# A change to a kernel

A Trainium2 kernel in Tile for eight cores. Each change is traced through the code before it is run; then its result is given, and at the end why.

## The inputs

From the reference program:

~~~python
kernel_name = 'mk_seq_preln_d1_jaxref_r4_8b9ab8'
~~~

The reference program's inputs, by name, type and shape, before any split over the cores:

~~~text
L0_attn_x: bfloat16 [2, 1024, 512]
L0_attn_Wq: bfloat16 [512, 64]
L0_attn_Wk: bfloat16 [512, 64]
L0_attn_Wv: bfloat16 [512, 128]
L0_attn_Wo: bfloat16 [128, 512]
L0_attn_Wb: bfloat16 [512, 64]
L0_attn_bb: bfloat16 [64]
L0_attn_Wd: bfloat16 [512, 64]
L0_attn_bd: bfloat16 [64]
L0_ffn_w1: bfloat16 [1408, 512]
L0_ffn_w2: bfloat16 [1408, 512]
L0_ffn_w3: bfloat16 [512, 1408]
~~~

## The kernel

This version passes the check below.

~~~python
import numpy as np
import ml_dtypes
from concourse import mybir
import concourse.bass as bass
from concourse.libnrt import PhysicalAddress, get_dma_mask_from_physical, logical_to_physical_core_id
A = mybir.AluOpType
F = mybir.ActivationFunctionType
ET = mybir.EngineType
BF = mybir.dt.bfloat16
F32 = mybir.dt.float32
F16 = mybir.dt.float16
I16 = mybir.dt.int16
U16 = mybir.dt.uint16
ALL8 = ("core_a", "core_b", "hbm")
EPS_LN = 1e-5
EPS_Q = 1e-8
NW = 1408 * 512
LEV = [64, 32, 16, 8, 4]
NLEV = len(LEV)
NCOL = 9
def input_shard_spec():
    return {
        "L0_attn_x": ("core_a", ("core_b", "hbm"), None),
        "L0_ffn_w1": (ALL8, None),
        "L0_ffn_w2": (ALL8, None),
        "L0_ffn_w3": (ALL8, None),
    }
def _tables():
    C = 128
    r = np.arange(C)[:, None]
    t = np.arange(C)[None, :]
    M = np.zeros((C, NCOL + 1, C), np.float32)
    M[:, 0] = -1.0 * (r <= t)
    for i, b in enumerate(LEV):
        mid = t // (2 * b) * 2 * b + b
        M[:, 1 + i] = -1.0 * np.where(t < mid, (r > t) & (r < mid), (r >= mid) & (r <= t))
    for j in range(3):
        M[:, 6 + j] = -1.0 * ((r <= t) & (r > 4 * (t // 4) + j))
    M[:, 9] = -1.0 * (r > t)
    mask = np.zeros((C, 3, C), np.float32)
    s = np.arange(C)[:, None]
    mask[:, 0] = (s // 4 == t // 4) & (s <= t)
    for i, b in ((1, 4), (2, 8)):
        mask[:, i] = (s // (2 * b) == t // (2 * b)) & (s % (2 * b) < b) & (t % (2 * b) >= b)
    return M.reshape(C, -1), mask.reshape(C, -1)
def kernel(tc, ins, outs):
    nc = tc.nc
    out = outs[0]
    G8 = [list(range(8))]
    x = ins["L0_attn_x"]
    M_np, mask_np = _tables()
    mt_d = nc.inline_tensor(M_np.astype(np.float16), name="mt")
    mk_d = nc.inline_tensor(mask_np.astype(np.float16), name="mk")
    id_d = nc.inline_tensor(np.eye(128, dtype=np.float32).astype(ml_dtypes.bfloat16), name="ident")
    cm_np = np.zeros((8, 128, 5), np.float32)
    for c in range(8):
        m = [1.0 if j < c % 4 else 0.0 for j in range(3)]
        cm_np[c, :] = [1 - m[1], 1 - m[2], m[0], m[1], m[2]]
    cm_d = nc.inline_tensor(cm_np, name="coremask")
    v, s, pe, gp, sy = nc.vector, nc.scalar, nc.tensor, nc.gpsimd, nc.sync
    with tc.sbuf_pool(name="sb", bufs=1) as sb, tc.psum_pool(name="ps", bufs=1) as ps:
        def T(shape, dt, name):
            return sb.tile(shape, dt, name=name)
        def P(tag, shape=None, dt=F32, name=None):
            return ps.tile(shape or [128, 512], dt, name=name or tag, tag=tag)
        MP = [(0, 2), (2, 6), (6, 11)]
        KP = [(0, 6), (6, 11)]
        gall = T([128, 8, 4], F32, "gall")
        sall = T([128, 8, 130], BF, "sall")
        w12all = [T([128, 8, (b - a) * 128], BF, f"w12all{i}") for i, (a, b) in enumerate(MP)]
        w3all = [T([128, 8, (b - a) * 64], BF, f"w3all{i}") for i, (a, b) in enumerate(KP)]
        land = [T([128, 8, 512], BF, "land0"), T([128, 8, 256], BF, "land1"), T([128, 8, 256], BF, "land2")]
        shared = [gall, sall] + w12all + w3all + land
        with tc.collective(replica_groups=G8, shared_outs=[t[:] for t in shared], sems=13) as cc, \
                tc.manual_schedule(engines={ET.PE, ET.Activation, ET.DVE, ET.SP, ET.Pool}):
            sem = iter(cc.sems)
            def bcast(dst, src):
                h = next(sem)
                inc = cc.remote_dma_broadcast_einops(dst[:], src, remote_sem=h, repeat="R p f -> S p R f")
                cc.wait_inc(h, inc, acquire=[dst[:]])
            s.preload_act_table_set("natural_log_exp_and_others")
            x_sb = T([128, 2, 512], BF, "x_sb")
            W3 = T([128, 3, 4, 64], BF, "W3")
            Wv = T([128, 4, 128], BF, "Wv")
            Wq = T([128, 4, 64], BF, "Wq")
            stage = T([128, 4, 64], BF, "stage_wb")
            v4 = lambda nm: ins[nm][:, :].rearrange("(p a) k -> p a k", a=4)
            w12 = [T([88, 2, 512], BF, f"w{i}s") for i in (1, 2)]
            w3s = T([64, 1408], BF, "w3s")
            Mt = T([128, 1280], F16, "Mt")
            mk = T([128, 384], F16, "mk")
            wo = T([128, 512], BF, "wo")
            cm = T([128, 5], F32, "cm")
            ident = T([128, 128], BF, "ident_sb")
            bb = T([128, 128], BF, "bb")
            bdc = T([128, 1], BF, "bdc")
            sy.dma_start(out=x_sb[:, 0, :], in_=x[0, 0:128, :])
            sy.dma_start(out=x_sb[:, 1, :], in_=x[0, 128:256, :])
            sy.dma_start(out=stage[:], in_=v4("L0_attn_Wb"))
            sy.dma_start(out=W3[:, 1], in_=v4("L0_attn_Wd"))
            sy.dma_start(out=W3[:, 2], in_=v4("L0_attn_Wk"))
            sy.dma_start(out=w12[0][:], in_=ins["L0_ffn_w1"][:, :].rearrange("(j p) d -> p j d", j=2))
            sy.dma_start(out=Mt[:, 1152:1280], in_=mt_d[:, 1152:1280])
            sy.dma_start(out=Wv[:], in_=v4("L0_attn_Wv"))
            sy.dma_start(out=w12[1][:], in_=ins["L0_ffn_w2"][:, :].rearrange("(j p) d -> p j d", j=2))
            sy.dma_start(out=w3s[:], in_=ins["L0_ffn_w3"][:, :])
            sy.dma_start(out=Mt[:, 0:1152], in_=mt_d[:, 0:1152])
            sy.dma_start(out=Wq[:], in_=v4("L0_attn_Wq"))
            sy.dma_start(out=wo[:], in_=ins["L0_attn_Wo"][:, :])
            pid_sp = sy.partition_id()
            sy.dma_start(out=cm[:], in_=cm_d[bass.ds(pid_sp, 1), :, :].rearrange("o p f -> (o p) f"))
            gp.dma_start(out=ident[:], in_=id_d[:, :])
            for i, nm in enumerate(("L0_attn_bb", "L0_attn_bd")):
                gp.dma_start(out=bb[:, i * 64:(i + 1) * 64], in_=ins[nm][:].rearrange("(o k) -> o k", o=1).to_broadcast([128, 64]))
            ones = T([128, 128], BF, "ones")
            gp.memset(ones[:], 1.0)
            onesf = T([128, 128], F32, "onesf")
            gp.memset(onesf[:], 1.0)
            neg = T([128, 128], F16, "neg")
            gp.memset(neg[:], -1.0)
            for c in range(2):
                gp.dma_start(out=bdc[c * 64:(c + 1) * 64, :], in_=ins["L0_attn_bd"][:].rearrange("(k o) -> k o", o=1))
            kz = T([128, 516], BF, "kz")
            gp.memset(kz[:], 0.0)
            tl = T([128, 2], F32, "tl")
            gp.memset(tl[:], 1.0)
            dmy = T([128, 128], BF, "dmy")
            v.memset(dmy[:], 0.0)
            epst = T([128, 1], F32, "epst")
            v.memset(epst[:], EPS_LN)
            gpart = T([128, 4], F32, "gpart")
            v.memset(gpart[:], 0.0)
            s_send = T([128, 130], BF, "s_send")
            v.memset(s_send[:, 128:130], 0.0)
            pid_v = v.partition_id()
            base_v = (pid_v // 4) * 4
            s.activation(W3[:, 0], stage[:], F.Copy, scale=-1.0)
            def fill(dst, n):
                for _ in range(n):
                    pe.matmul(dst[:, 0:128], lhsT=dmy[:], rhs=dmy[:], start=True, stop=True)
            fill(P("b4", name="DM"), 35)
            def stats(src, tag):
                st = T([128, 6], F32, "st" + tag)
                v.bn_stats(st[:], src)
                mv = T([128, 2], F32, "mv" + tag)
                return lambda: (v.bn_aggr(mv[:], st[:]), mv)[1]
            rs, sd, dg, dr = {}, {}, {}, {}
            def rstd(c, mv):
                lv = T([128, 1], F32, f"lv{c}")
                s.activation(lv[:], mv[:, 1:2], F.Ln, bias=epst[:])
                rs[c], sd[c] = T([128, 1], F32, f"rs{c}"), T([128, 1], F32, f"sd{c}")
                dg[c], dr[c] = T([128, 128], BF, f"dg{c}"), T([128, 128], F32, f"dr{c}")
                s.activation(sd[c][:], lv[:], F.Exp, scale=0.5)
                s.activation(rs[c][:], lv[:], F.Exp, scale=-0.5)
                gp.tensor_scalar(out=dr[c][:], in0=ident[:], scalar1=rs[c][:], scalar2=None, op0=A.mult)
            def diag(c):
                v.tensor_scalar(out=dg[c][:], in0=ident[:], scalar1=sd[c][:], scalar2=None, op0=A.mult)
            xT = T([128, 4, 256], BF, "xT")
            xc = T([128, 2, 512], BF, "xc")
            tpx = [P("b3", [128, 4, 128], BF, "tpx0"), P("b7", [128, 4, 128], BF, "tpx1")]
            TM = [P(f"b{c}", name=f"TM{c}") for c in range(2)]
            KM = P("b4", name="KM")
            V = P("b2", name="V")
            def xpose(c):
                for a in range(4):
                    pe.transpose(tpx[c][:, a, :], xc[:, c, :].rearrange("p (d a) -> p a d", a=4)[:, a, :], ident[:])
            def proj(c):
                cs = slice(c * 128, (c + 1) * 128)
                for a in range(4):
                    pe.matmul(TM[c][:, 0:192], lhsT=xT[:, a, cs], rhs=W3[:, :, a, :], start=(a == 0), stop=False)
                pe.matmul(TM[c][:, 0:128], lhsT=dg[c][:], rhs=bb[:], start=False, stop=True)
            def projv(c):
                cs = slice(c * 128, (c + 1) * 128)
                for a in range(4):
                    pe.matmul(V[:, c * 128:(c + 1) * 128], lhsT=xT[:, a, cs], rhs=Wv[:, a, :], start=(a == 0), stop=(a == 3))
            def projk(c, g, w):
                cs = slice(c * 128, (c + 1) * 128)
                o = (KM if g else V)[c * 64:(c + 1) * 64, g * 128:(g + 1) * 128]
                for a in range(4):
                    pe.matmul(o, lhsT=w[:, a, :], rhs=xT[:, a, cs], start=(a == 0), stop=(a == 3))
            ab = T([88, 2, 1024], BF, "ab")
            ab3 = T([64, 1408], BF, "ab3")
            def absw(dst, src):
                v.tensor_scalar(out=dst.bitcast(U16), in0=src.bitcast(U16), scalar1=0x7FFF, scalar2=None, op0=A.bitwise_and)
            raw12 = T([128, 1408], BF, "raw12")
            tpw = {}
            def wpose(i, mm=(0, 11)):
                if i < 2:
                    tp = tpw[i] = P(f"b{5 + i}", [128, 4, 176], BF, f"tpw{i}")
                    for k in range(4):
                        for j in range(2):
                            pe.transpose(tp[:, k, j * 88:(j + 1) * 88], w12[i][:, j, k * 128:(k + 1) * 128], ident[0:88, 0:88])
                else:
                    if 2 not in tpw:
                        tpw[2] = P("b6", [128, 11, 64], BF, "tpw3")
                    tp = tpw[2]
                    for m in range(*mm):
                        pe.transpose(tp[:, m, :], w3s[:, m:1408:11], ident[0:64, 0:64])
            def wevac(i, p, f):
                a, b = MP[p]
                o = raw12[:, a * 128:b * 128].rearrange("p (q m w k) -> p w k q m", q=16, w=2, k=4)[:, i]
                f(o, tpw[i][:].rearrange("p k (q m) -> p k q m", m=11)[:, :, :, a:b])
            e = T([128, 2, 128], F32, "e")
            u = T([128, 2, 128], F32, "u")
            l = T([128, 2, 128], F32, "l")
            L = T([128, 2, 64], F16, "L")
            Lf = L[:].rearrange("p c k -> p (c k)")
            dtm = T([128, 2, 64], F32, "dtm")
            dk = T([128, 2, 64], F32, "dk")
            vsb = T([128, 2, 128], BF, "vsb")
            ek = T([128, 128], F32, "ek")
            uk = T([128, 128], F32, "uk")
            lk = T([128, 128], F32, "lk")
            zt = T([128, 2, 64], F32, "zt")
            rk = T([128, 128], F32, "rk")
            dt = T([128, 128], F32, "dt")
            nm = T([128, 1], F32, "nm")
            def sp_u(dst, src):
                v.tensor_scalar(out=dst, in0=src, scalar1=1e18, scalar2=1.0, op0=A.min, op1=A.add)
            def sp_L(c):
                v.tensor_tensor(out=L[:, c], in0=zt[:, c], in1=l[:, c, 0:64], op=A.max)
            def sp_d(c):
                v.scalar_tensor_tensor(out=dtm[:, c], in0=TM[c][:, 64:128], scalar=rs[c][:], in1=l[:, c, 64:128], op0=A.mult, op1=A.max)
            def sp_z(c):
                v.tensor_scalar(out=zt[:, c], in0=TM[c][:, 0:64], scalar1=rs[c][:], scalar2=6.0e4, op0=A.mult, op1=A.min)
            GP = None
            def magsum(i):
                src, n, k1 = (ab[:, i], 88, 8) if i < 2 else (ab3, 64, 11)
                for k in range(k1):
                    pe.matmul(GP[:, i:i + 1], lhsT=src[:, k * 128:(k + 1) * 128], rhs=ones[0:n, 0:1], start=(k == 0), stop=(k == k1 - 1))
            mv0 = stats(x_sb[:, 0], "a0")()
            v.tensor_scalar(out=nm[:], in0=mv0[:, 0:1], scalar1=-1.0, scalar2=None, op0=A.mult)
            s.activation(xc[:, 0], x_sb[:, 0], F.Identity, bias=nm[:])
            xpose(0)
            mv1 = stats(x_sb[:, 1], "a1")()
            v.tensor_scalar(out=xc[:, 1], in0=x_sb[:, 1], scalar1=mv1[:, 0:1], scalar2=None, op0=A.subtract)
            v.tensor_scalar(out=bb[:, 0:64], in0=bb[:, 0:64], scalar1=-1.0, scalar2=None, op0=A.mult)
            rstd(0, mv0)
            rstd(1, mv1)
            bdf = T([128, 1], F32, "bdf")
            gp.tensor_copy(bdf[:], bdc[:])
            gp.dma_start(out=mk[:], in_=mk_d[:, :])
            xpose(1)
            v.tensor_copy(xT[:, :, 0:128], tpx[0][:])
            diag(0)
            v.tensor_copy(xT[:, :, 128:256], tpx[1][:])
            diag(1)
            proj(0)
            proj(1)
            s.activation(e[:, 0], TM[0][:, 0:128], F.Exp, scale=rs[0][:])
            s.activation(e[:, 1], TM[1][:, 0:128], F.Exp, scale=rs[1][:])
            wpose(0)
            wevac(0, 0, s.copy)
            sp_z(0)
            sp_u(u[:, 0], e[:, 0])
            sp_u(u[:, 1], e[:, 1])
            sp_z(1)
            s.activation(l[:, 0], u[:, 0], F.Ln)
            s.activation(l[:, 1], u[:, 1], F.Ln)
            wevac(0, 1, s.copy)
            projv(0)
            projv(1)
            for c in range(2):
                pe.matmul(V[c * 64:(c + 1) * 64, 256:384], lhsT=onesf[:, 0:64], rhs=dr[c][:], start=True, stop=True)
            for c in range(2):
                projk(c, 2, W3[:, 1])
            s.copy(rk[:], V[:, 256:384])
            sp_L(0)
            sp_L(1)
            for c in range(2):
                s.activation(vsb[:, c], V[:, c * 128:(c + 1) * 128], F.Copy, scale=rs[c][:])
            wevac(0, 2, s.copy)
            GP = P("b3", name="GP")
            sp_d(0)
            sp_d(1)
            for c in range(2):
                v.scalar_tensor_tensor(out=dk[:, c], in0=TM[c][:, 128:192], scalar=rs[c][:], in1=dtm[:, c], op0=A.mult, op1=A.mult)
            v.tensor_tensor(out=dt[:], in0=KM[:, 256:384], in1=rk[:], op=A.mult)
            absw(ab[:, 0], w12[0][:].rearrange("p j d -> p (j d)"))
            s.activation(ek[:], dt[:], F.Exp, bias=bdf[:])
            sfx = Mt[:, 1152:1280]
            SU = P("b7", name="SU")
            pe.matmul(SU[:, 64:128], lhsT=sfx, rhs=L[:, 1, :], start=True, stop=True)
            pe.matmul(SU[:, 128:192], lhsT=sfx, rhs=L[:, 0, :], start=True, stop=True)
            pe.matmul(SU[:, 0:64], lhsT=sfx, rhs=L[:, 0, :], start=True, stop=False)
            pe.matmul(SU[:, 0:64], lhsT=neg[:], rhs=L[:, 1, :], start=False, stop=True)
            for h in range(2):
                hs = slice(h * 64, h * 64 + 64)
                pe.matmul(SU[hs, 192:193], lhsT=L[:, 0, :], rhs=neg[:, 0:1], start=True, stop=False)
                pe.matmul(SU[hs, 192:193], lhsT=L[:, 1, :], rhs=neg[:, 0:1], start=False, stop=True)
            pe.matmul(SU[64:128, 193:194], lhsT=L[:, 0, :], rhs=neg[:, 0:1], start=True, stop=True)
            wpose(1)
            absw(ab[:, 1], w12[1][:].rearrange("p j d -> p (j d)"))
            sp_u(uk[:], ek[:])
            absw(ab3[:], w3s[:])
            for i in range(3):
                magsum(i)
            v.tensor_copy(gpart[:, 0:3], GP[:, 0:3])
            bcast(gall, gpart[:])
            es = T([128, 192], F32, "es")
            s.activation(es[:], SU[:, 0:192], F.Exp)
            s.activation(s_send[:, 128:129], SU[:, 192:193], F.Exp)
            s.activation(tl[64:128, 0:1], SU[64:128, 193:194], F.Exp)
            s.activation(lk[:], uk[:], F.Ln)
            for p in range(3):
                wevac(1, p, s.copy)
            for c in range(2):
                projk(c, 1, W3[:, 2])
            DA = P("b5", name="DA")
            pe.matmul(DA[:], lhsT=Lf, rhs=Mt[:, 512:1024], start=True, stop=True)
            ks = T([128, 192], BF, "ks")
            v.tensor_tensor(out=ks[:, 0:128], in0=es[:, 0:128], in1=dk[:].rearrange("p c k -> p (c k)"), op=A.mult)
            v.tensor_tensor(out=ks[:, 128:192], in0=es[:, 128:192], in1=dk[:, 0], op=A.mult)
            dkm = T([128, 128], F32, "dkm")
            dkb = T([128, 128], BF, "dkb")
            v.scalar_tensor_tensor(out=dkm[:], in0=dt[:], scalar=bdf[:], in1=lk[:], op0=A.add, op1=A.max)
            v.tensor_tensor(out=dkm[:], in0=dkm[:], in1=rk[:], op=A.mult)
            E = T([128, NCOL, 128], BF, "E")
            Ef = E[:].rearrange("p n t -> p (n t)")
            s.activation(Ef[:, 512:1024], DA[:], F.Exp)
            wom = T([128, 1], F32, "wom")
            woj = T([128, 512], BF, "woj")
            woc = T([128, 512], BF, "woc")
            s.activation(woj[:], wo[:], F.Copy, scale=1.0 / 512, accum_out=wom[:])
            ST = P("b1", name="ST")
            for h in range(2):
                hs = slice(h * 64, h * 64 + 64)
                for c in range(2):
                    pe.matmul(ST[hs, 0:128], lhsT=ks[:, c * 64:(c + 1) * 64], rhs=vsb[:, c, :], start=(c == 0), stop=(c == 1))
            pe.matmul(ST[64:128, 128:256], lhsT=ks[:, 128:192], rhs=vsb[:, 0, :], start=True, stop=True)
            for c in range(2):
                projk(c, 0, Wq)
            GD = P("b7", name="GD")
            GA = GD[:, 0:32]
            pe.matmul(GA, lhsT=onesf[:], rhs=gall[:].rearrange("p r f -> p (r f)"), start=True, stop=True)
            pe.matmul(GD[:, 128:256], lhsT=Lf, rhs=Mt[:, 1024:1152], start=True, stop=True)
            DB = P("b0", name="DB")
            pe.matmul(DB[:], lhsT=Lf, rhs=Mt[:, 0:512], start=True, stop=True)
            qb = T([128, 128], BF, "qb")
            v.tensor_copy(s_send[:, 0:128], ST[:, 0:128])
            v.tensor_tensor(out=qb[:], in0=V[:, 0:128], in1=rk[:], op=A.mult)
            bcast(sall, s_send[:])
            v.tensor_tensor(out=dkb[:], in0=KM[:, 128:256], in1=dkm[:], op=A.mult)
            wpose(2)
            gam = T([128, 4], F32, "gam")
            inv = T([128, 4], F32, "inv")
            v.tensor_reduce(out=gam[:], in_=GA.rearrange("p (r f) -> p f r", r=8), axis=mybir.AxisListType.X, op=A.add)
            v.tensor_copy(kz[:].rearrange("p (j s) -> p j s", s=129)[:, :, 0:128:4], dkb[:].rearrange("p (t j) -> p j t", j=4))
            s.activation(Ef[:, 1024:1152], GD[:, 128:256], F.Exp)
            s.activation(Ef[:, 0:512], DB[:], F.Exp)
            raw3 = T([128, 704], BF, "raw3")
            SC, OT, Y = {}, {}, {}
            for c in range(2):
                SC[c] = P("b3" if c else "b5", name=f"SC{c}")
            Q = T([128, NCOL, 128], BF, "Q")
            K = T([128, NLEV, 128], BF, "K")
            def qmul(a, b):
                v.tensor_tensor(out=Q[:, a:b], in0=E[:, a:b], in1=qb[:].unsqueeze(1).to_broadcast([128, b - a, 128]), op=A.mult)
            def kmul(a, b):
                v.tensor_tensor(out=K[:, a:b], in0=E[:, 1 + a:1 + b], in1=dkb[:].unsqueeze(1).to_broadcast([128, b - a, 128]), op=A.mult)
            cp = T([128, 3], F32, "cp")
            gp.tensor_scalar(out=cp[:], in0=cm[:, 2:5], scalar1=tl[:, 0:1], scalar2=None, op0=A.mult)
            v.tensor_scalar(out=inv[:], in0=gam[:], scalar1=1.0 / NW, scalar2=EPS_Q, op0=A.mult, op1=A.add)
            gp.tensor_tensor(out=Q[:, 8], in0=E[:, 8], in1=qb[:], op=A.mult)
            qmul(4, 8)
            v.reciprocal(inv[:], inv[:])
            kmul(3, 5)
            qmul(1, 4)
            gp.tensor_tensor(out=Q[:, 0], in0=E[:, 0], in1=qb[:], op=A.mult)
            kmul(0, 3)
            q12 = T([128, 176, 2, 4], I16, "q12")
            q3 = T([128, 704], I16, "q3")
            s12 = T([128, 1408], BF, "s12")
            s3 = T([128, 704], BF, "s3")
            r12 = raw12[:].rearrange("p (i w k) -> p i w k", w=2, k=4)
            q12f = q12[:].rearrange("p i w k -> p (i w k)")
            am = T([128, 2, 512], BF, "am")
            def score_a():
                for j in range(4):
                    for c in range(2):
                        rows = slice(c * 64, (c + 1) * 64)
                        rhs = qb[rows, :] if j == 3 else Q[rows, 6 + j, :]
                        pe.matmul(SC[c][:, 0:128], lhsT=kz[rows, j * 128:(j + 1) * 128], rhs=rhs, start=(j == 0), stop=(j == 3))
                for i, li in ((1, 4), (2, 3)):
                    for c in range(2):
                        rows = slice(c * 64, (c + 1) * 64)
                        pe.matmul(SC[c][:, i * 128:(i + 1) * 128], lhsT=K[rows, li, :], rhs=Q[rows, 1 + li, :], start=True, stop=True)
            def score_b(c):
                rows = slice(c * 64, (c + 1) * 64)
                S = SC[c]
                for li in range(3):
                    b = LEV[li]
                    for p0 in range(0, 128, 2 * b):
                        pe.matmul(S[p0:p0 + b, 384 + p0 + b:384 + p0 + 2 * b], lhsT=K[rows, li, p0:p0 + b], rhs=Q[rows, 1 + li, p0 + b:p0 + 2 * b], start=True, stop=True)
            def attend(c, lo, hi):
                o = OT[c][:, 0:128]
                for i in range(lo, hi):
                    pe.matmul(o, lhsT=vsb[:, c, :], rhs=am[:, c, i * 128:(i + 1) * 128], start=(i == 0), stop=False)
            Qw = T([128, 3, 128], BF, "Qw")
            def incoming(c):
                rows = slice(c * 64, (c + 1) * 64)
                o = OT[c][:, 0:128]
                for j in (2, 1, 0):
                    pe.matmul(o, lhsT=Sl[rows, j, :], rhs=Qw[rows, j], start=False, stop=(j == 0))
            oT = T([128, 256], BF, "oT")
            yT = T([128, 2, 4, 128], BF, "yT")
            sq = T([128, 2, 4, 128], BF, "sq")
            rb = T([128, 2, 128], F32, "rb")
            rl = T([128, 2, 128], F32, "rl")
            x2T = T([128, 2, 4, 128], BF, "x2T")
            ysb = T([128, 2, 512], F32, "ysb")
            YT, SS = {}, {}
            def centred_x(c, h):
                b = (("b5", "b6") if c else ("b4", "b1"))[h]
                YT.setdefault(c, {})[h] = P(b, [128, 2, 128], F32, f"YT{c}{b}")
                for a in (2 * h, 2 * h + 1):
                    pe.matmul(YT[c][a // 2][:, a % 2], lhsT=xc[:, c, a * 128:(a + 1) * 128], rhs=ident[:], start=(a % 2 == 0), stop=False)
            def centred_o(c):
                for a in range(4):
                    pe.matmul(YT[c][a // 2][:, a % 2], lhsT=woc[:, a * 128:(a + 1) * 128], rhs=oT[:, c * 128:(c + 1) * 128], start=False, stop=(a % 2 == 1))
            def sq_out(c, h):
                s.activation(sq[:, c, 2 * h:2 * h + 2], YT[c][h][:], F.Square)
                v.tensor_copy(yT[:, c, 2 - 2 * h:4 - 2 * h], YT[c][1 - h][:])
            def sumsq(c):
                SS[c] = P("b3", [128, 128], F32, f"SS{c}")
                for a in range(4):
                    pe.matmul(SS[c][:], lhsT=ones[:], rhs=sq[:, c, a], start=(a == 0), stop=(a == 3))
            def rstd_y(c):
                s.activation(rl[:, c], SS[c][:], F.Ln, scale=1.0 / 512, bias=epst[:])
                s.activation(rb[:, c], rl[:, c], F.Exp, scale=-0.5)
            def scale_y(c):
                v.tensor_tensor(out=x2T[:, c], in0=yT[:, c], in1=rb[:, c].unsqueeze(1).to_broadcast([128, 4, 128]), op=A.mult)
            def rows_x(c):
                Y[c] = P("b7", name=f"Y{c}")
                pe.matmul(Y[c][:], lhsT=ident[:], rhs=x_sb[:, c, :], start=True, stop=False)
            def rows_o(c):
                pe.matmul(Y[c][:], lhsT=oT[:, c * 128:(c + 1) * 128], rhs=wo[:], start=False, stop=True)
            def quant_v(p):
                a, b = MP[p][0] * 16, MP[p][1] * 16
                for w in range(2):
                    v.tensor_scalar(out=q12[:, a:b, w, :], in0=r12[:, a:b, w, :], scalar1=inv[:, w:w + 1], scalar2=1.0, op0=A.mult, op1=A.min)
                quant_b(p)
            def quant_a(p):
                a, b = MP[p][0] * 16, MP[p][1] * 16
                for w in range(2):
                    s.activation(q12[:, a:b, w, :], r12[:, a:b, w, :], F.Copy, scale=inv[:, w:w + 1])
            def quant_b(p):
                a, b = MP[p][0] * 128, MP[p][1] * 128
                v.tensor_scalar(out=s12[:, a:b], in0=q12f[:, a:b], scalar1=1.0, scalar2=-1.0, op0=A.min, op1=A.max)
                bcast(w12all[p], s12[:, a:b])
            quant_a(0)
            S0 = T([128, 128], BF, "S0")
            s.copy(S0[64:128], ST[64:128, 128:256])
            s.copy(raw3[:], tpw[2][:].rearrange("p m h -> p (m h)"))
            rows_x(0)
            for c in range(2):
                fill(SC[c][:, 384:512], 1)
            score_a()
            score_b(0)
            score_b(1)
            centred_x(0, 0)
            centred_x(0, 1)
            tt = T([128, 2], F32, "tt")
            cw = T([128, 2], F32, "cw")
            Sl = T([128, 3, 128], BF, "Sl")
            quant_b(0)
            v.tensor_tensor(out=tt[:], in0=sall[:, bass.ds(base_v + 1, 2), 128], in1=cm[:, 0:2], op=A.max)
            gp.tensor_scalar(out=cw[:], in0=cp[:, 0:2], scalar1=tt[:, 1:2], scalar2=None, op0=A.mult)
            gp.tensor_scalar(out=Qw[:, 0], in0=Q[:, 0], scalar1=cw[:, 0:1], scalar2=tt[:, 0:1], op0=A.mult, op1=A.mult)
            s.activation(Qw[:, 2], Q[:, 0], F.Copy, scale=cp[:, 2:3])
            v.tensor_tensor(out=am[:, 0, 0:384], in0=SC[0][:, 0:384], in1=mk[:], op=A.mult)
            s.copy(am[:, 0, 384:512], SC[0][:, 384:512])
            s.activation(Qw[:, 1], Q[:, 0], F.Copy, scale=cw[:, 1:2])
            v.tensor_copy(Sl[:], sall[:, bass.ds(base_v, 3), 0:128])
            v.tensor_tensor(out=am[:, 1, 0:384], in0=SC[1][:, 0:384], in1=mk[:], op=A.mult)
            s.copy(am[:, 1, 384:512], SC[1][:, 384:512])
            v.tensor_scalar(out=woc[:], in0=wo[:], scalar1=wom[:], scalar2=None, op0=A.subtract)
            OT[0] = P("b2", name="OT0")
            attend(0, 0, 4)
            centred_x(1, 1)
            incoming(0)
            OT[1] = P("b0", name="OT1")
            attend(1, 0, 4)
            s.copy(oT[:, 0:128], OT[0][:, 0:128])
            quant_v(1)
            centred_o(0)
            pe.matmul(OT[1][:, 0:128], lhsT=S0[64:128], rhs=Q[64:128, 0, :], start=False, stop=False)
            incoming(1)
            centred_x(1, 0)
            sq_out(0, 0)
            s.copy(oT[:, 128:256], OT[1][:, 0:128])
            sq_out(0, 1)
            quant_v(2)
            v.tensor_scalar(out=q3[:], in0=raw3[:], scalar1=inv[:, 2:3], scalar2=1.0, op0=A.mult, op1=A.min)
            rows_o(0)
            sumsq(0)
            rstd_y(0)
            centred_o(1)
            sq_out(1, 0)
            sq_out(1, 1)
            scale_y(0)
            hid = T([128, 2, 11, 128], BF, "hid")
            GR = [(0, 2), (2, 4), (4, 6), (6, 8), (8, 10), (10, 11)]
            XB = [4, 1, 5, 6, 2]
            xn = [0]
            def up(c, g, raw=False):
                m0, m1 = GR[g]
                n = m1 - m0
                X = P(f"b{XB[xn[0] % 5]}", [128, 2, 2, 128], F32, f"X{c}_{g}")
                xn[0] += 1
                for w in range(2):
                    for m in range(m0, m1):
                        pi = [i for i, (a, b) in enumerate(MP) if a <= m < b][0]
                        st8 = (MP[pi][1] - MP[pi][0]) * 8
                        wv = w12all[pi][:].rearrange("p r f -> p (r f)").rearrange("p (c s) -> p s c", s=st8)
                        for k in range(4):
                            pe.matmul(X[:, w, m - m0, :], lhsT=wv[:, (m - MP[pi][0]) * 8 + w * 4 + k, :], rhs=(yT if raw else x2T)[:, c, k, :], start=(k == 0), stop=(k == 3))
                return X
            def gate(c, g, X, raw=False):
                m0, m1 = GR[g]
                n = m1 - m0
                sg = sb.tile([128, 2, 128], F32, name="sg", tag="sg", bufs=3)
                s.activation(sg[:, 0:n], X[:, 0, 0:n], F.Sigmoid)
                (gp if raw else v).tensor_tensor(out=hid[:, c, m0:m1, :], in0=X[:, 1, 0:n], in1=sg[:, 0:n], op=A.mult)
            def scaled(c, X):
                Xs = sb.tile([128, 2, 2, 128], F32, name="Xs", tag="Xs", bufs=4)
                v.tensor_tensor(out=Xs[:], in0=X[:], in1=rb[:, c].unsqueeze(1).unsqueeze(1).to_broadcast([128, 2, 2, 128]), op=A.mult)
                return Xs
            def down(c, d0, d1, m0=0, m1=11):
                for m in range(m0, m1):
                    pi = [i for i, (a, b) in enumerate(KP) if a <= m < b][0]
                    wv = w3all[pi][:].rearrange("p r (m d) -> p m r d", d=64)
                    pe.matmul(Z[c, d0][:, d0 * 64:d1 * 64], lhsT=hid[:, c, m, :], rhs=wv[:, m - KP[pi][0], d0:d1], start=(m == 0), stop=(m == 10))
            def settle(c, d0, d1):
                v.tensor_tensor(out=zsb[:, c, d0:d1], in0=Z[c, d0 // 64][:, d0:d1], in1=ysb[:, c, d0:d1], op=A.add)
            zsb = T([128, 2, 512], BF, "zsb")
            Z = {}
            X = up(0, 0, True)
            sumsq(1)
            rstd_y(1)
            s.preload_act_table_set("sigmoid_and_others")
            s.copy(ysb[:, 0], Y[0][:])
            Xs = [scaled(0, X)]
            v.tensor_scalar(out=s3[:], in0=q3[:], scalar1=-1.0, scalar2=None, op0=A.max)
            for i in range(len(KP)):
                bcast(w3all[i], s3[:, KP[i][0] * 64:KP[i][1] * 64])
            X = up(1, 0, True)
            Xs.append(scaled(1, X))
            scale_y(1)
            gate(0, 0, Xs[0], True)
            gate(1, 0, Xs[1], True)
            for c, g in ((0, 1), (0, 2), (1, 1), (0, 3), (0, 4), (0, 5)):
                gate(c, g, up(c, g))
                if (c, g) == (1, 1):
                    Y[1] = P("b0", name="Y1")
                    pe.matmul(Y[1][:], lhsT=oT[:, 128:256], rhs=wo[:], start=True, stop=True)
                    v.tensor_tensor(out=ysb[:, 1], in0=Y[1][:], in1=x_sb[:, 1], op=A.add)
            Z[0, 0] = P("b3", name="Z0")
            down(0, 0, 8)
            settle(0, 0, 512)
            for g in range(2, 6):
                gate(1, g, up(1, g))
            pieces = [(0, 0, 512, 1), (1, 0, 256, 2), (1, 256, 512, 2)]
            for i, b in enumerate(("b0", "b7", "b3", "b2")):
                Z[1, 2 * i] = P(b, name=f"Z1{i}")
            down(1, 0, 2, 0, 8)
            down(1, 2, 4, 0, 8)
            down(1, 0, 2, 8, 11)
            settle(1, 0, 128)
            down(1, 2, 4, 8, 11)
            settle(1, 128, 256)
            for i in (2, 3):
                down(1, 2 * i, 2 * i + 2)
                settle(1, 128 * i, 128 * i + 128)
            psem = list(sem)[:6]
            ov = out[:, :, :].rearrange("b t d -> (b t) d").rearrange("(r c p) d -> c p r d", c=2, p=128)
            for arm in tc.SwitchCoreId([ET.Pool, ET.SP], n=128):
                r = arm.logical % 8
                phys = [logical_to_physical_core_id(arm.logical - r + q, arm.node_id_4, trn_type="TRN2") for q in range(8)]
                masks = [get_dma_mask_from_physical(p, phys[0]) for p in phys]
                pa = PhysicalAddress.from_phys(phys[0], node_id=arm.node_id_4)
                for i, (c, d0, d1, n) in enumerate(pieces):
                    w = (d1 - d0) // n
                    for p in range(0, d1 - d0 if r else 0, w):
                        cc.remote_dma(land[i][:, r, p:p + w], zsb[:, c, d0 + p:d0 + p + w], remote_sem=psem[2 * i + (r >= 4)], pid=pa.pnc, routing_id=pa.rid, dma_engine_mask=masks[r])
                    if not r:
                        sy.dma_start(out=ov[c][:, 0, d0:d1], in_=zsb[:, c, d0:d1])
                        for h, (a, b) in enumerate(((1, 4), (4, 8))):
                            cc.wait_inc(psem[2 * i + h], n * sum(bin(masks[q]).count("1") for q in range(a, b)), acquire=[land[i][:, a:b]])
                            sy.dma_start(out=ov[c][:, a:b, d0:d1], in_=land[i][:, a:b])
~~~

## The check

Each version is built for the chip and then run in the instruction-level simulator with its race detector on. The run must end, and the outputs must be finite and agree with the reference within bounds. A version can fail by a data race, a semaphore race, a deadlock, NaN or inf, wrong values, a read of memory that it has not written, or a refusal by the build. The simulator fills memory that was never written with NaN and refuses most reads of bytes that still belong to an earlier tile. Tile gives a tile its slot at its first write; tiles of one tag take their slots in the order in which the code first writes them, while other ready work may be reordered; a deadlock over slots is found when the kernel is built. The race detector takes semaphore waits and drains, with what follows from them, as order. Queue order serves between TensorE's matmuls and transposes, except in the row-tile case below; on another engine it does not order a compute instruction's write after an earlier compute instruction's read, whatever the distance. It also counts as data races, when nothing orders them, two engines on one PSUM bank and 32-partition quadrant, reads included; two matmuls from different row tiles of one tiling mode into one bank and quadrant; and two Pool instructions in which different Q7 cores both read or both write the same 16 partitions, the cores being counted from each operand's start partition. A wait on an engine's compute instruction covers its earlier compute instructions. Most reads of SBUF or PSUM bytes last written under another tensor's name are refused, padding included.

## Change 1, to the kernel above

~~~diff
--- before.py
+++ after.py
@@ -245,19 +245,20 @@
             diag(0)
             v.tensor_copy(xT[:, :, 128:256], tpx[1][:])
             diag(1)
+            wpose(0)
             proj(0)
             proj(1)
+            wevac(0, 0, s.copy)
+            wevac(0, 1, s.copy)
             s.activation(e[:, 0], TM[0][:, 0:128], F.Exp, scale=rs[0][:])
             s.activation(e[:, 1], TM[1][:, 0:128], F.Exp, scale=rs[1][:])
-            wpose(0)
-            wevac(0, 0, s.copy)
+            absw(ab[:, 0], w12[0][:].rearrange("p j d -> p (j d)"))
+            sp_u(u[:, 0], e[:, 0])
             sp_z(0)
-            sp_u(u[:, 0], e[:, 0])
             sp_u(u[:, 1], e[:, 1])
             sp_z(1)
             s.activation(l[:, 0], u[:, 0], F.Ln)
             s.activation(l[:, 1], u[:, 1], F.Ln)
-            wevac(0, 1, s.copy)
             projv(0)
             projv(1)
             for c in range(2):
@@ -269,15 +270,13 @@
             sp_L(1)
             for c in range(2):
                 s.activation(vsb[:, c], V[:, c * 128:(c + 1) * 128], F.Copy, scale=rs[c][:])
-            wevac(0, 2, s.copy)
             GP = P("b3", name="GP")
             sp_d(0)
             sp_d(1)
             for c in range(2):
                 v.scalar_tensor_tensor(out=dk[:, c], in0=TM[c][:, 128:192], scalar=rs[c][:], in1=dtm[:, c], op0=A.mult, op1=A.mult)
             v.tensor_tensor(out=dt[:], in0=KM[:, 256:384], in1=rk[:], op=A.mult)
-            absw(ab[:, 0], w12[0][:].rearrange("p j d -> p (j d)"))
-            s.activation(ek[:], dt[:], F.Exp, bias=bdf[:])
+            absw(ab[:, 1], w12[1][:].rearrange("p j d -> p (j d)"))
             sfx = Mt[:, 1152:1280]
             SU = P("b7", name="SU")
             pe.matmul(SU[:, 64:128], lhsT=sfx, rhs=L[:, 1, :], start=True, stop=True)
@@ -290,20 +289,13 @@
                 pe.matmul(SU[hs, 192:193], lhsT=L[:, 1, :], rhs=neg[:, 0:1], start=False, stop=True)
             pe.matmul(SU[64:128, 193:194], lhsT=L[:, 0, :], rhs=neg[:, 0:1], start=True, stop=True)
             wpose(1)
-            absw(ab[:, 1], w12[1][:].rearrange("p j d -> p (j d)"))
-            sp_u(uk[:], ek[:])
-            absw(ab3[:], w3s[:])
-            for i in range(3):
-                magsum(i)
-            v.tensor_copy(gpart[:, 0:3], GP[:, 0:3])
-            bcast(gall, gpart[:])
             es = T([128, 192], F32, "es")
             s.activation(es[:], SU[:, 0:192], F.Exp)
+            s.activation(ek[:], dt[:], F.Exp, bias=bdf[:])
             s.activation(s_send[:, 128:129], SU[:, 192:193], F.Exp)
             s.activation(tl[64:128, 0:1], SU[64:128, 193:194], F.Exp)
-            s.activation(lk[:], uk[:], F.Ln)
-            for p in range(3):
-                wevac(1, p, s.copy)
+            wevac(0, 2, s.copy)
+            magsum(0)
             for c in range(2):
                 projk(c, 1, W3[:, 2])
             DA = P("b5", name="DA")
@@ -311,10 +303,13 @@
             ks = T([128, 192], BF, "ks")
             v.tensor_tensor(out=ks[:, 0:128], in0=es[:, 0:128], in1=dk[:].rearrange("p c k -> p (c k)"), op=A.mult)
             v.tensor_tensor(out=ks[:, 128:192], in0=es[:, 128:192], in1=dk[:, 0], op=A.mult)
+            sp_u(uk[:], ek[:])
+            s.activation(lk[:], uk[:], F.Ln)
+            for p in range(3):
+                wevac(1, p, s.copy)
+            absw(ab3[:], w3s[:])
             dkm = T([128, 128], F32, "dkm")
             dkb = T([128, 128], BF, "dkb")
-            v.scalar_tensor_tensor(out=dkm[:], in0=dt[:], scalar=bdf[:], in1=lk[:], op0=A.add, op1=A.max)
-            v.tensor_tensor(out=dkm[:], in0=dkm[:], in1=rk[:], op=A.mult)
             E = T([128, NCOL, 128], BF, "E")
             Ef = E[:].rearrange("p n t -> p (n t)")
             s.activation(Ef[:, 512:1024], DA[:], F.Exp)
@@ -328,6 +323,8 @@
                 for c in range(2):
                     pe.matmul(ST[hs, 0:128], lhsT=ks[:, c * 64:(c + 1) * 64], rhs=vsb[:, c, :], start=(c == 0), stop=(c == 1))
             pe.matmul(ST[64:128, 128:256], lhsT=ks[:, 128:192], rhs=vsb[:, 0, :], start=True, stop=True)
+            magsum(1)
+            magsum(2)
             for c in range(2):
                 projk(c, 0, Wq)
             GD = P("b7", name="GD")
@@ -338,6 +335,10 @@
             pe.matmul(DB[:], lhsT=Lf, rhs=Mt[:, 0:512], start=True, stop=True)
             qb = T([128, 128], BF, "qb")
             v.tensor_copy(s_send[:, 0:128], ST[:, 0:128])
+            v.scalar_tensor_tensor(out=dkm[:], in0=dt[:], scalar=bdf[:], in1=lk[:], op0=A.add, op1=A.max)
+            v.tensor_copy(gpart[:, 0:3], GP[:, 0:3])
+            bcast(gall, gpart[:])
+            v.tensor_tensor(out=dkm[:], in0=dkm[:], in1=rk[:], op=A.mult)
             v.tensor_tensor(out=qb[:], in0=V[:, 0:128], in1=rk[:], op=A.mult)
             bcast(sall, s_send[:])
             v.tensor_tensor(out=dkb[:], in0=KM[:, 128:256], in1=dkm[:], op=A.mult)
~~~

### Trace

1. The diff, in order.
- Hunk 1: `wpose(0)` (tile `tpw0`, tag b5) moves ahead of `proj`. `wevac(0, 0)` and `wevac(0, 1)` move ahead of the `e` exps. `absw(ab[:, 0])` moves up, and `sp_z(0)` swaps with the first `sp_u`.
- Hunk 2: `wevac(0, 2)`, the early `ek` and the first `absw` leave, and `absw(ab[:, 1])` comes up.
- Hunk 3: the block `sp_u(uk)`, `absw(ab3)`, three `magsum`, `gpart` copy and `bcast(gall, ...)` leaves. `ek` now follows `es`; `wevac(0, 2)` and `magsum(0)` are added before `DA`.
- Hunk 4: `sp_u(uk)`, `lk`, `wevac(1, p)` and `absw(ab3)` are placed after `ks`; the two `dkm` instructions leave.
- Hunk 5: `magsum(1)` and `magsum(2)` follow `ST`.
- Hunk 6: after the `s_send` copy come the first `dkm` op, the `gpart` copy, `bcast(gall, gpart[:])` and the second `dkm` op.

2. Does b5 still pass in order from `tpw0` to `DA`? `tpw0` is read by `wevac(0, 0)`, `(0, 1)` and `(0, 2)`. The last is now on the scalar queue after `tl` and before `Ef[:, 512:1024]`, which reads `DA`. The `DA` matmul waits for `wevac(0, 2)`. That evacuation sits behind `es`, `ek`, `s_send` and `tl`, which need `SU` and `dt`, all issued earlier on PE and DVE. No cycle forms.

3. Does `wpose(0)` have its operands? It reads `w12[0]` and `ident`, both loaded by earlier DMAs. Its outputs are BF transposes into [128, 4, 176], 1408 bytes, inside a bank. `wpose(1)` uses b6 and its three `wevac(1, p)` precede `wpose(2)`, which takes b6 next. This closes.

4. Softplus chain for K: `dt` is written before `ek`, `ek` before `sp_u(uk[:], ek[:])`, `uk` before `lk`, and `lk` before the moved `dkm`. `dkm` is multiplied by `rk` before `dkb` reads it. `bdf` is unchanged. The order of values holds.

5. `magsum`: `GP` in b3 follows `tpx0`, read long before by `xT[:, :, 0:128]`. `magsum(0)` reads `ab[:, 0]`, written in hunk 1. `magsum(1)` reads `ab[:, 1]`, written in hunk 2. `magsum(2)` reads `ab3`, written in hunk 4. The three accumulation groups run one after another in columns 0, 1 and 2. The Trainium skill's PSUM page says `first_mm` clears bits and not data, so completed columns survive. `gpart[:, 0:3]` reads `GP` after all three, and column 3 is zero from the memset. `GP` ends before `SC1` takes b3.

6. Who fills `gall` before its first read? The only writer is `bcast(gall, gpart[:])`, whose body issues the broadcast and then `cc.wait_inc(h, inc, acquire=[dst[:]])`. Its only reader is `pe.matmul(GA, lhsT=onesf[:], rhs=gall[:].rearrange(...), start=True, stop=True)`. Before the change the broadcast stood well above that matmul. In the new text the sequence is: `magsum(1)`, `magsum(2)`, `projk(c, 0, Wq)`, `GD`, the `GA` matmul, the `GD[:, 128:256]` matmul, `DB`, `qb`, the `s_send` copy, first `dkm`, the `gpart` copy, and only then `bcast(gall, ...)`. Hunks 5 and 6 leave the `GA` line between them unmoved.

7. Might dependency tracking bring the read after the broadcast anyway? Dependencies follow the order in which accesses are traced, and at the `GA` line `gall` has no earlier broadcast into it or acquire. PE is in `manual_schedule`. So `GA` gets no wait on `h`; the broadcast can at most be held behind the read. No memset touches `gall`. On this core all 8 x 4 columns are unwritten at that point unless peers happen to be far ahead, and no peer's write is ordered with the read either.

8. Follow the data: the matmul would consume NaN fill, `gam` would sum NaN, `inv` would become NaN, and the quantised weights would be spoiled. The read itself is the first event. An unordered arrival from a peer would also be a race, but every core must first finish its own `gpart` copy, after `magsum(2)`, and then a DMA of about 2 µs, while `GA` comes only a few matmuls after `magsum(2)`.

9. The semaphore iterator: `gall` still takes the first, `sall` the second, so numbering is intact. `ST` is read by the `s_send` copy first, unaffected.

10. Weighing: the slots, PSUM banks and softplus chain close. The decisive fault is the `GA` matmul reading `gall` before `bcast(gall, gpart[:])` writes it, on every schedule. The forecast is a read of never-written memory; NaN or a race on `gall` are the weaker alternatives for how it is reported.

Verdict before the run: it reads memory that it has not written, or goes out of bounds (chance of passing: 3 in 100).

### Result

The version read memory that it had not written, or went out of bounds.

~~~text
concourse.bass_interp.WorkerFailure: Worker process crashed during simulation: 1 (exit code 1), 2 (exit code 1), 3 (exit code 1), 4 (exit code 1), 5 (exit code 1), 6 (exit code 1), 7 (exit code 1), 8 (exit code 1)
Worker 1 raised RuntimeError: Attempt to read data for sbuf tensor gall_100 (id: 6) accessed memory that's uninitialized
(The other workers' errors are in this exception's `raised`, and on stderr.)
~~~

## Trying a fix

Step 6 found this fault. The message's `gall_100` is the tile `gall`, which the `GA` matmul reads with no broadcast into it or acquire traced before it; all eight workers crashed, and worker 1's error is printed. The matmul has to follow `bcast(gall, gpart[:])` and precede `gam`.

~~~diff
--- before.py
+++ after.py
@@ -330,5 +330,4 @@
             GD = P("b7", name="GD")
             GA = GD[:, 0:32]
-            pe.matmul(GA, lhsT=onesf[:], rhs=gall[:].rearrange("p r f -> p (r f)"), start=True, stop=True)
             pe.matmul(GD[:, 128:256], lhsT=Lf, rhs=Mt[:, 1024:1152], start=True, stop=True)
             DB = P("b0", name="DB")
@@ -344,4 +343,5 @@
             v.tensor_tensor(out=dkb[:], in0=KM[:, 128:256], in1=dkm[:], op=A.mult)
             wpose(2)
+            pe.matmul(GA, lhsT=onesf[:], rhs=gall[:].rearrange("p r f -> p (r f)"), start=True, stop=True)
             gam = T([128, 4], F32, "gam")
             inv = T([128, 4], F32, "inv")
~~~

The matmul now follows the acquire of `gall`, so it waits for the count. Neither broadcast's source depends on it, so no cycle between cores forms. Its `start=True` comes after the other group in b7 is complete and clears only bits; columns 128 to 255 keep their data. Both readers of `GD` and the next b7 tile, `Y0`, still follow it. The remaining risk is a fault in the moved softplus or evacuation lines that the early crash hid. Chance of passing: 91 in 100.

The patched version passed the check.

The run confirms that `GA` below `bcast(gall, gpart[:])` passes the check; the patched version was not run on a chip. The patch cures the fault and keeps every move of change 1. It gives up only the place of `GA` ahead of the `GD[:, 128:256]` and `DB` matmuls and `wpose(2)`. By the code, the `gpart` copy and the broadcast could instead move up, between `magsum(2)` and `GA`.

## Why change 1 failed

As called here, `cc.wait_inc` holds no engine by itself: of this core's reads and writes of the acquired buffer, only those traced after it wait for the count. In the original kernel the broadcast stood well before `GA`, so the acquire covered the read.

A chip would be harmed too. By the code, nothing makes the matmul wait, so it would sum whatever bytes the buffer held, and `gam` and `inv`, hence the quantised weights, would be wrong. Not run on a chip.

The trace in hindsight. The forecast was right. Step 6 decided it, by listing the instructions from `magsum(1)` to the late `bcast(gall, ...)` and finding `GA` among them; step 7 added that no earlier acquire exists. Both hold. The result settles step 10's doubt over how the fault would be reported: as an uninitialized read, not NaN or a race.

Step 7's rule holds for `wait_inc`: of the accesses of the acquired buffer, only those traced after the acquire wait for it; the patched version passes by relying on it. Step 8's estimate of the peers' timing was a guess. Step 10's view that the slots, banks and softplus chain close is borne out by the patched version, which keeps those moves.

To carry over. When a change moves a broadcast that carries its own `wait_inc` acquire, or moves a reader of its destination, list every reader of the data it brings and check that each is still traced after the acquire; a reader left above gets no wait from it.
